# Pre-norm graph attention layer with adjacency mask and residual output

A Trainium2 kernel in raw Bass, and a series of changes to it. Each change is traced through the code, then its result is given.

For each of 8 batches the kernel normalises x, applies relu, forms q, k and v, runs masked softmax attention over 1024 nodes with 8 heads, and adds the projected result to x. A batch is 64 units of one head by 128 query rows, in four chunks of 16; scores run three units ahead, and a four-slot `ring` carries each unit from masked scores through `Exp` and division to the transposes. TensorE does products and transposes, VectorE masks and takes row minima, ScalarE does `Relu` and `Exp`, Pool divides, and SP loads x, spreads the split q and k over partitions and stores the output. Each engine has its own in-order stream, and counting semaphores that only rise order the engines among each other. Operands of the next batch are prepared inside the current one at the steps listed in `PREP`.

## The reference

~~~python
import numpy as np
import jax
import jax.numpy as jnp
def _softmax(x, axis=-1):
    return jax.nn.softmax(x, axis=axis)
def _gelu(x):
    return jax.nn.gelu(x, approximate=True)
def _silu(x):
    return jax.nn.silu(x)
def _sigmoid(x):
    return jax.nn.sigmoid(x)
def _layernorm(x, axis=-1, eps=1e-05):
    m = jnp.mean(x, axis=axis, keepdims=True)
    v = jnp.var(x, axis=axis, keepdims=True)
    return (x - m) / jnp.sqrt(v + eps)
def _scatter_add(tgt, idx, src, axis=0):
    return tgt.at[idx].add(src)
def _segment_sum(src, seg, n):
    return jax.ops.segment_sum(src, seg, n)
kernel_name = 'mk_adj_preln_d1_adj_r2_7eca2c'
def setup_inputs(seed: int=0):
    np.random.seed(seed)
    _w = jnp.asarray
    def _rec_inputs():
        import jax
        import jax.numpy as jnp
        _gk = jax.random.key(seed)
        x = -0.0002928 + 1 * jax.random.normal(jax.random.fold_in(_gk, 1), (8, 1024, 256), jnp.float32)
        _a = jax.random.bernoulli(jax.random.fold_in(_gk, 2), 0.00390625, (1024, 1024))
        _af = _a.astype(jnp.float32)
        adj = _af
        return (x, adj)
    x, adj = _rec_inputs()
    def _L0_gnn_setup():
        import jax, jax.numpy as jnp
        import numpy as np
        B, N, D, H = (4, 1024, 256, 8)
        HD = D // H
        key = jax.random.key(seed)
        ks = jax.random.split(key, 10)
        x = jax.random.normal(ks[0], (B, N, D), dtype=jnp.float32)
        adj = (jax.random.uniform(ks[1], (N, N)) < 0.1).astype(jnp.float32)
        s = 1.0 / np.sqrt(D)
        Wq = jax.random.normal(ks[2], (D, D), dtype=jnp.float32) * s
        Wk = jax.random.normal(ks[3], (D, D), dtype=jnp.float32) * s
        Wv = jax.random.normal(ks[4], (D, D), dtype=jnp.float32) * s
        Wo = jax.random.normal(ks[5], (D, D), dtype=jnp.float32) * s
        bq = jnp.zeros((D,), jnp.float32)
        bk = jnp.zeros((D,), jnp.float32)
        bv = jnp.zeros((D,), jnp.float32)
        bo = jnp.zeros((D,), jnp.float32)
        return {'x': x, 'adj': adj, 'Wq': Wq, 'bq': bq, 'Wk': Wk, 'bk': bk, 'Wv': Wv, 'bv': bv, 'Wo': Wo, 'bo': bo}
    _L0_gnn_all = _L0_gnn_setup()
    _L0_gnn_in = {k: v for k, v in _L0_gnn_all.items() if k in ('Wq', 'bq', 'Wk', 'bk', 'Wv', 'bv', 'Wo', 'bo')}
    del _L0_gnn_all
    return {'x': x, 'adj': adj, 'L0_gnn_Wq': _L0_gnn_in['Wq'], 'L0_gnn_bq': _L0_gnn_in['bq'], 'L0_gnn_Wk': _L0_gnn_in['Wk'], 'L0_gnn_bk': _L0_gnn_in['bk'], 'L0_gnn_Wv': _L0_gnn_in['Wv'], 'L0_gnn_bv': _L0_gnn_in['bv'], 'L0_gnn_Wo': _L0_gnn_in['Wo'], 'L0_gnn_bo': _L0_gnn_in['bo']}
def reference(x, adj, L0_gnn_Wq, L0_gnn_bq, L0_gnn_Wk, L0_gnn_bk, L0_gnn_Wv, L0_gnn_bv, L0_gnn_Wo, L0_gnn_bo):
    import jax
    import jax.numpy as jnp
    def _L0_gnn_ref(x, adj, Wq, bq, Wk, bk, Wv, bv, Wo, bo):
        import jax, jax.numpy as jnp
        import numpy as np
        B, N, D, H = (4, 1024, 256, 8)
        HD = D // H
        b, n, d = x.shape
        q = (x @ Wq + bq).reshape(b, n, H, HD)
        k = (x @ Wk + bk).reshape(b, n, H, HD)
        v = (x @ Wv + bv).reshape(b, n, H, HD)
        scores = jnp.einsum('bqhd,bkhd->bhqk', q, k) / jnp.sqrt(jnp.float32(HD))
        scores = scores + (1.0 - adj)[None, None, :, :] * -1000000000.0
        attn = jax.nn.softmax(scores, axis=-1)
        out = jnp.einsum('bhqk,bkhd->bqhd', attn, v).reshape(b, n, d)
        return out @ Wo + bo
    h = jnp.maximum(_layernorm(x, axis=-1), 0.0)
    x = x + _L0_gnn_ref(h, adj, L0_gnn_Wq, L0_gnn_bq, L0_gnn_Wk, L0_gnn_bk, L0_gnn_Wv, L0_gnn_bv, L0_gnn_Wo, L0_gnn_bo)
    return x
_drawn_inputs = setup_inputs
def setup_inputs(seed=0):
    import zlib
    import numpy as np
    out = dict(_drawn_inputs(seed))
    spreads = {'L0_gnn_bq': (0.0, 0.664),
     'L0_gnn_bk': (0.0, 0.8),
     'L0_gnn_bv': (0.0, 0.1),
     'L0_gnn_bo': (0.0, 0.1)}
    factors = {}
    for name, (base, spread) in spreads.items():
        noise = np.random.default_rng([zlib.crc32(name.encode()), seed]).standard_normal(out[name].shape)
        drawn = base * np.exp(spread * noise) if base else spread * noise
        out[name] = jnp.asarray(drawn.astype(out[name].dtype))
    for name, factor in factors.items():
        out[name] = (out[name] * factor).astype(out[name].dtype)
    return out
~~~

## The kernel

This version passes the check below.

~~~python
from contextlib import ExitStack
import concourse.bass as bass
from concourse import mybir
F32 = mybir.dt.float32
F32R = mybir.dt.float32r
ALU = mybir.AluOpType
ACT = mybir.ActivationFunctionType
P = 128
DMA = 16
def graph_attention(nc, x, adj, Wq, bq, Wk, bk, Wv, bv, Wo, bo, out):
    B, N, D = x.shape
    HD = 32
    HG = P // HD
    G = D // P
    TILES = N // P
    QH = 512
    HALVES = N // QH
    QT = QH // P
    CHUNKS = G * HALVES
    CU = HG * QT
    U = CHUNKS * CU
    QUARTERS = N // 256
    AHEAD = 3
    RING = AHEAD + 1
    SCALE = -float(HD) ** -0.5
    REP = 4 * HG * DMA
    PREP = [("q", 1, 0, 0), ("k", (1, 0), 4, 0), ("v", (1, 0), 5, 0), ("v", (1, 1), 6, 0), ("k", (1, 1), 8, 0),
            ("q", 2, 14, 0), ("q", 3, 30, 0),
            ("h", 0, 32, 1), ("h", 1, 33, 1), ("h", 2, 40, 1), ("h", 3, 41, 1),
            ("k", (0, 0), 42, 1), ("v", (0, 0), 43, 1), ("v", (0, 1), 44, 1), ("k", (0, 1), 46, 1),
            ("o", (0, 0), 49, 0), ("o", (0, 1), 50, 0), ("q", 0, 52, 1),
            ("o", (1, 0), U, 0), ("o", (1, 1), U, 0)]
    FIRST = [("h", 0), ("h", 1), ("h", 2), ("h", 3), ("k", (0, 0)), ("k", (0, 1)),
             ("v", (0, 0)), ("v", (0, 1)), ("q", 0)]
    STATS_AT = {18: 0, 20: 1, 35: 2, 37: 3}
    NTH = {"h": {q: q + 1 for q in range(QUARTERS)},
           "qk": {("k", (0, 0)): 1, ("k", (0, 1)): 2, ("q", 0): 3, ("q", 1): 4, ("k", (1, 0)): 5, ("k", (1, 1)): 6,
                  ("q", 2): 7, ("q", 3): 8},
           "v": {(0, 0): 1, (0, 1): 2, (1, 0): 3, (1, 1): 4},
           "o": {(0, 0): 1, (0, 1): 2, (1, 0): 3, (1, 1): 4}}
    OPERANDS_FOR_CHUNK = [3, 4, 7, 8]
    def nth(b, what, arg):
        if what in "qk":
            return 8 * b + NTH["qk"][(what, arg)]
        return 4 * b + NTH[what][arg]
    def prep_at(s, last):
        return [(w, a, n) for w, a, at, n in PREP if at == s and not (last and n)]
    def wait_apart(eng, semaphore, value):
        eng.wait_ge(semaphore, value)
        eng.sem_inc(wait_passed, 1)
    with ExitStack() as ctx:
        def sb(name, shape, dt=F32):
            return ctx.enter_context(nc.sbuf_tensor(name, shape, dt))
        def ps(name, shape):
            return ctx.enter_context(nc.psum_tensor(name, shape, F32))
        def sem(name):
            return ctx.enter_context(nc.semaphore(name))
        mask = sb("mask", [P, TILES, N])
        k4 = [sb(f"k4_{g}", [P, HG, N], F32R) for g in range(G)]
        q4 = [sb(f"q4_{i}", [P, HG, QH], F32R) for i in range(2)]
        split_hi = sb("split_hi", [P, QH], F32R)
        split_lo = sb("split_lo", [P, QH], F32R)
        v_sb = [sb(f"v_{g}", [P, TILES, P]) for g in range(G)]
        ring = sb("ring", [P, RING, N])
        probs_t = sb("probs_t", [P, HG, TILES, QH])
        xh = sb("xh", [P, 2, 2, D])
        h_t = sb("h_t", [P, G, N])
        attn_t = sb("attn_t", [P, HALVES + 1, QH])
        res = sb("res", [P, 2, 2, D])
        wq_sb, wk_sb, wv_sb, wo_sb = (sb(n, [P, G, D]) for n in ("wq_sb", "wk_sb", "wv_sb", "wo_sb"))
        bq_sb, bk_sb = sb("bq_sb", [P, G]), sb("bk_sb", [P, G])
        bv_sb, bo_sb = sb("bv_sb", [P, D]), sb("bo_sb", [P, D])
        ident = sb("ident", [P, P])
        rowmin, rowsum, rowinv = (sb(n, [P, RING]) for n in ("rowmin", "rowsum", "rowinv"))
        stats = sb("stats", [P, 2, 6])
        moments = sb("moments", [P, 2, 2])
        var_eps, rstd, minus_half = (sb(n, [P, 2]) for n in ("var_eps", "rstd", "minus_half"))
        scores = [ps(f"scores_{i}", [P, N]) for i in range(2)]
        block_t = [ps(f"block_t_{i}", [P, QT * P]) for i in range(2)]
        attn = ps("attn", [P, QH])
        prep = ps("prep", [P, QH])
        adj_loaded = [sem(f"adj_loaded_{i}") for i in range(TILES)]
        wk_loaded, wq_loaded, wv_loaded, wo_loaded = (sem(f"w{n}_loaded") for n in "kqvo")
        biases_loaded = sem("biases_loaded")
        x_loaded = [sem(f"x_loaded_{i}") for i in range(2)]
        res_loaded = [sem(f"res_loaded_{i}") for i in range(2)]
        y_stored = [sem(f"y_stored_{i}") for i in range(2)]
        ident_zeroed, ident_ready = sem("ident_zeroed"), sem("ident_ready")
        half_ready, mask_ready, wq_scaled = sem("half_ready"), sem("mask_ready"), sem("wq_scaled")
        bn_done, aggr_done, var_ready, rstd_ready = (sem(n) for n in ("bn_done", "aggr_done", "var_ready", "rstd_ready"))
        xn_ready = sem("xn_ready")
        product = {"h": sem("h_product"), "qk": sem("qk_product"), "v": sem("v_product"), "o": sem("o_product")}
        h_ready, hi_ready, split_ready, v_ready, y_ready = (
            sem(n) for n in ("h_ready", "hi_ready", "split_ready", "v_ready", "y_ready"))
        spread_done = sem("spread_done")
        res_biased = sem("res_biased")
        scores_ready = sem("scores_ready")
        masked_ready = sem("masked_ready")
        exp_ready = sem("exp_ready")
        inv_ready = sem("inv_ready")
        probs_ready = sem("probs_ready")
        block_ready = [sem(f"block_ready_{i}") for i in range(2)]
        block_taken = [sem(f"block_taken_{i}") for i in range(2)]
        half_used = [sem(f"half_used_{i}") for i in range(2)]
        attn_taken = sem("attn_taken")
        wait_passed = sem("wait_passed")
        def unit(u):
            return u // (HALVES * CU), u // CU % HALVES, u // QT % HG, u % QT
        def quarter_view(t, b, q):
            return t[b, q * 256:(q + 1) * 256, :].rearrange("(t p) d -> p t d", p=P)
        block = ctx.enter_context(nc.Block())
        @block.sync
        def _(sp):
            def spread(b, what, arg, first=False):
                wait_apart(sp, split_ready, nth(b, what, arg))
                if not first:
                    back = CU * (arg - 1) if what == "q" else HALVES * CU * (arg[0] - 1)
                    wait_apart(sp, scores_ready, U * b + back)
                for j in range(HG):
                    for r in range(4):
                        if what == "k":
                            part = (split_hi, split_hi, split_lo, split_lo)[r]
                            dst = k4[arg[0]][r * HD:(r + 1) * HD, j, arg[1] * QH:(arg[1] + 1) * QH]
                        else:
                            part = (split_hi, split_lo)[r % 2]
                            dst = q4[arg % 2][r * HD:(r + 1) * HD, j, :]
                        sp.dma_start(dst.bitcast(F32), part[j * HD:(j + 1) * HD, :].bitcast(F32)).then_inc(spread_done, DMA)
            def load_x(b, q):
                sp.dma_start(xh[:, q % 2, :, :], quarter_view(x, b, q)).then_inc(x_loaded[q % 2], DMA)
            def load_res(b, half):
                for p in range(2):
                    wait_apart(sp, y_stored[p], DMA * (2 * b + half))
                    sp.dma_start(res[:, p, :, :], quarter_view(x, b, 2 * half + p)).then_inc(res_loaded[p], DMA)
            def store_y(b, half):
                for p in range(2):
                    wait_apart(sp, y_ready, nth(b, "o", (half, p)))
                    sp.dma_start(quarter_view(out, b, 2 * half + p), res[:, p, :, :]).then_inc(y_stored[p], DMA)
            load_x(0, 0)
            load_x(0, 1)
            for v, t in ((bq, bq_sb), (bk, bk_sb)):
                sp.dma_start(t[:, :], v.rearrange("(g p) -> p g", p=P),
                             allow_slow_non_contiguous=True).then_inc(biases_loaded, DMA)
            for v, t in ((bv, bv_sb), (bo, bo_sb)):
                sp.dma_start(t[:, :], v.partition_broadcast(P)).then_inc(biases_loaded, DMA)
            for q in (2, 3):
                wait_apart(sp, product["h"], nth(0, "h", q - 2))
                load_x(0, q)
            for what, arg in FIRST:
                if what in "qk":
                    spread(0, what, arg, first=True)
            def batch(b, last):
                spread(b, "q", 1)
                spread(b, "k", (1, 0))
                spread(b, "k", (1, 1))
                if not last:
                    wait_apart(sp, product["h"], nth(b, "h", QUARTERS - 1))
                    load_x(b + 1, 0)
                    load_x(b + 1, 1)
                spread(b, "q", 2)
                load_res(b, 0)
                spread(b, "q", 3)
                if not last:
                    for q in (2, 3):
                        wait_apart(sp, product["h"], nth(b + 1, "h", q - 2))
                        load_x(b + 1, q)
                    spread(b + 1, "k", (0, 0))
                    spread(b + 1, "k", (0, 1))
                store_y(b, 0)
                load_res(b, 1)
                if not last:
                    spread(b + 1, "q", 0)
                store_y(b, 1)
            with sp.Fori(0, B - 1) as b:
                batch(b, False)
            batch(B - 1, True)
            for p in range(2):
                sp.wait_ge(y_stored[p], DMA * 2 * B)
        @block.tensor
        def _(pe):
            def prep_product(b, what, arg):
                if what == "h":
                    pe.wait_ge(xn_ready, nth(b, "h", arg))
                    for c in range(G):
                        for t in range(2):
                            mm = pe.transpose(prep[:, (2 * c + t) * P:(2 * c + t + 1) * P],
                                              xh[:, arg % 2, t, c * P:(c + 1) * P], ident[:, :])
                    mm.then_inc(product["h"], 1)
                elif what in "qk":
                    g, half = divmod(arg, HALVES) if what == "q" else arg
                    w = wq_sb if what == "q" else wk_sb
                    for c in range(G):
                        mm = pe.matmul(prep[:, :], w[:, c, g * P:(g + 1) * P], h_t[:, c, half * QH:(half + 1) * QH],
                                       start=(c == 0), stop=(c == G - 1))
                    mm.then_inc(product["qk"], 1)
                elif what == "v":
                    g, half = arg
                    for t in range(QT):
                        at = half * QH + t * P
                        for c in range(G):
                            mm = pe.matmul(prep[:, t * P:(t + 1) * P], h_t[:, c, at:at + P],
                                           wv_sb[:, c, g * P:(g + 1) * P], start=(c == 0), stop=(c == G - 1))
                    mm.then_inc(product["v"], 1)
                else:
                    half, pair = arg
                    pe.wait_ge(attn_taken, CHUNKS * b + HALVES + half + 1)
                    for t in range(2):
                        at = (2 * pair + t) * P
                        for g in range(G):
                            mm = pe.matmul(prep[:, t * D:(t + 1) * D], attn_t[:, half if g == 0 else HALVES, at:at + P],
                                           wo_sb[:, g, :], start=(g == 0), stop=(g == G - 1))
                    mm.then_inc(product["o"], 1)
            def prep_bank_free(b, what, arg):
                free = {"h": h_ready, "q": split_ready, "k": split_ready, "v": v_ready, "o": y_ready}[what]
                pe.wait_ge(free, nth(b, what, arg))
            def score(b, u, first=False):
                g, half, j, qt = unit(u)
                if u % CU == 0:
                    pe.wait_ge(spread_done, REP * (8 * b + OPERANDS_FOR_CHUNK[u // CU]))
                if not (first and u < 2):
                    pe.wait_ge(masked_ready, U * b + u - 1)
                for n in range(N // QH):
                    mm = pe.matmul(scores[u % 2][:, n * QH:(n + 1) * QH], q4[half][:, j, qt * P:(qt + 1) * P],
                                   k4[g][:, j, n * QH:(n + 1) * QH], start=True, stop=True)
                mm.then_inc(scores_ready, 1)
            def transposes(b, u):
                pe.wait_ge(probs_ready, U * b + u + 1)
                for i in range(2):
                    pe.wait_ge(block_taken[i], U * b + u)
                    for t in range(QT):
                        at = (i * QT + t) * P
                        mm = pe.transpose(block_t[i][:, t * P:(t + 1) * P], ring[:, u % RING, at:at + P], ident[:, :])
                    mm.then_inc(block_ready[i], 1)
            def attend(b, c):
                for i in range(2):
                    pe.wait_ge(block_taken[i], U * b + CU * (c + 1))
                pe.wait_ge(v_ready, nth(b, "v", (c // HALVES, 1)))
                pe.wait_ge(attn_taken, CHUNKS * b + c)
                for kt in range(TILES):
                    for j in range(HG):
                        mm = pe.matmul(attn[j * HD:(j + 1) * HD, :], v_sb[c // HALVES][:, kt, j * HD:(j + 1) * HD],
                                       probs_t[:, j, kt, :], start=(kt == 0), stop=(kt == TILES - 1))
                    if kt % QT == QT - 1:
                        mm.then_inc(half_used[kt // QT], 1)
            pe.wait_ge(ident_ready, 1)
            for n, (what, arg) in enumerate(FIRST):
                if n > 0:
                    prep_bank_free(0, *FIRST[n - 1])
                if (what, arg) == ("k", (0, 0)):
                    pe.wait_ge(wk_loaded, DMA)
                if (what, arg) == ("v", (0, 0)):
                    pe.wait_ge(wv_loaded, DMA)
                if (what, arg) == ("q", 0):
                    pe.wait_ge(wq_scaled, 1)
                prep_product(0, what, arg)
            pe.wait_ge(wo_loaded, DMA)
            for u in range(AHEAD):
                score(0, u, first=True)
            def batch(b, last):
                before = None
                for s in range(U):
                    if s + AHEAD < U:
                        score(b, s + AHEAD)
                    elif s < U - 1 and not last:
                        score(b + 1, s + AHEAD - U)
                    for what, arg, n in prep_at(s, last):
                        if before is None:
                            prep_bank_free(b, "q", 0)
                            pe.wait_ge(y_ready, 4 * b)
                        else:
                            prep_bank_free(*before)
                        before = (b + n, what, arg)
                        prep_product(*before)
                    if s % CU == 0 and s > 0:
                        attend(b, s // CU - 1)
                    transposes(b, s)
                if not last:
                    score(b + 1, AHEAD - 1)
                attend(b, CHUNKS - 1)
                for what, arg, n in prep_at(U, last):
                    prep_bank_free(*before)
                    before = (b, what, arg)
                    prep_product(*before)
            with pe.Fori(0, B - 1) as b:
                batch(b, False)
            batch(B - 1, True)
        @block.vector
        def _(dve):
            def moments_of(b, q):
                dve.wait_ge(x_loaded[q % 2], DMA * (2 * b + q // 2 + 1))
                for t in range(2):
                    bn = dve.bn_stats(stats[:, t, :], xh[:, q % 2, t, :])
                bn.then_inc(bn_done, 1)
                wait_apart(dve, bn_done, nth(b, "h", q))
                for t in range(2):
                    aggr = dve.bn_aggr(moments[:, t, :], stats[:, t, :])
                aggr.then_inc(aggr_done, 1)
                dve.wait_ge(aggr_done, nth(b, "h", q))
                dve.tensor_scalar(var_eps[:, :], moments[:, :, 1], 1e-5, None, ALU.add).then_inc(var_ready, 1)
            def normalise_x(b, q):
                dve.wait_ge(rstd_ready, nth(b, "h", q))
                for t in range(2):
                    ts = dve.tensor_scalar(xh[:, q % 2, t, :], xh[:, q % 2, t, :], moments[:, t, 0:1], rstd[:, t:t + 1],
                                           ALU.subtract, ALU.mult)
                ts.then_inc(xn_ready, 1)
            def prep_out(b, what, arg, first=False):
                if what in "qk":
                    g = arg // HALVES if what == "q" else arg[0]
                    dve.wait_ge(hi_ready, nth(b, what, arg))
                    dve.scalar_tensor_tensor(out=split_lo[:, :], in0=prep[:, :],
                                             scalar=(bq_sb if what == "q" else bk_sb)[:, g:g + 1],
                                             in1=split_hi[:, :].bitcast(F32),
                                             op0=ALU.add, op1=ALU.subtract).then_inc(split_ready, 1)
                elif what == "v":
                    g, half = arg
                    dve.wait_ge(product["v"], nth(b, what, arg))
                    if not first:
                        dve.wait_ge(half_used[1], CHUNKS * b + HALVES * (g - 1))
                    bias = bv_sb[:, g * P:(g + 1) * P].unsqueeze(1).broadcast_to([P, QT, P])
                    dve.tensor_tensor(v_sb[g][:, half * QT:(half + 1) * QT, :],
                                      prep[:, :].rearrange("p (t n) -> p t n", n=P), bias, ALU.add).then_inc(v_ready, 1)
                elif what == "o":
                    half, pair = arg
                    dve.wait_ge(product["o"], nth(b, what, arg))
                    dve.wait_ge(res_biased, nth(b, what, arg))
                    dve.tensor_tensor(res[:, pair, :, :], prep[:, :].rearrange("p (t n) -> p t n", n=D),
                                      res[:, pair, :, :], ALU.add).then_inc(y_ready, 1)
            def mask_and_min(b, u, first=False):
                g, half, j, qt = unit(u)
                dve.wait_ge(mask_ready, half * QT + qt + 1)
                if not first:
                    dve.wait_ge(block_ready[1], U * b + u + 1 - RING)
                wait_apart(dve, scores_ready, U * b + u + 1)
                slot = u % RING
                dve.tensor_tensor_reduce(ring[:, slot, :], scores[u % 2][:, :], mask[:, half * QT + qt, :], 1.0, 3.4e38,
                                         ALU.add, ALU.min, rowmin[:, slot:slot + 1]).then_inc(masked_ready, 1)
            def invert_sum(b, u):
                dve.wait_ge(exp_ready, U * b + u + 1)
                slot = u % RING
                dve.reciprocal(rowinv[:, slot:slot + 1], rowsum[:, slot:slot + 1]).then_inc(inv_ready, 1)
            def take_block(b, u):
                g, half, j, qt = unit(u)
                dve.wait_ge(block_ready[0], U * b + u + 1)
                if u % CU == 0:
                    dve.wait_ge(half_used[0], CHUNKS * b + u // CU)
                dve.tensor_copy(probs_t[:, j, 0:QT, qt * P:(qt + 1) * P],
                                block_t[0][:, :].rearrange("p (t n) -> p t n", n=P)).then_inc(block_taken[0], 1)
            for q in range(QUARTERS):
                moments_of(0, q)
                normalise_x(0, q)
            dve.wait_ge(wq_loaded, DMA)
            dve.wait_ge(biases_loaded, 4 * DMA)
            dve.tensor_scalar(bq_sb[:, :], bq_sb[:, :], SCALE, None, ALU.mult)
            dve.tensor_scalar(wq_sb[:, :, :], wq_sb[:, :, :], SCALE, None, ALU.mult).then_inc(wq_scaled, 1)
            dve.wait_ge(wq_scaled, 1)
            for what, arg in FIRST:
                prep_out(0, what, arg, first=True)
            for u in range(AHEAD):
                mask_and_min(0, u, first=True)
            for u in range(AHEAD - 1):
                invert_sum(0, u)
            def batch(b, last):
                for s in range(U):
                    if s == U - 1:
                        take_block(b, s)
                    for at, todo in ((s + AHEAD, mask_and_min), (s + AHEAD - 1, invert_sum)):
                        if at < U:
                            todo(b, at)
                        elif not last:
                            todo(b + 1, at - U)
                    if s < U - 1:
                        take_block(b, s)
                    for what, arg, n in prep_at(s, last):
                        prep_out(b + n, what, arg)
                    if not last:
                        if s in STATS_AT:
                            moments_of(b + 1, STATS_AT[s])
                        if s - 1 in STATS_AT:
                            normalise_x(b + 1, STATS_AT[s - 1])
                for what, arg, n in prep_at(U, last):
                    prep_out(b, what, arg)
            with dve.Fori(0, B - 1) as b:
                batch(b, False)
            batch(B - 1, True)
        @block.scalar
        def _(act):
            def prep_out(b, what, arg, first=False):
                if what == "h":
                    act.wait_ge(product["h"], nth(b, what, arg))
                    act.activation(h_t[:, :, arg * 256:(arg + 1) * 256], prep[:, :].rearrange("p (c n) -> p c n", c=G),
                                   ACT.Relu).then_inc(h_ready, 1)
                elif what in "qk":
                    g = arg // HALVES if what == "q" else arg[0]
                    act.wait_ge(product["qk"], nth(b, what, arg))
                    if not (first and nth(0, what, arg) == 1):
                        act.wait_ge(spread_done, REP * (nth(b, what, arg) - 1))
                    act.activation(split_hi[:, :], prep[:, :], ACT.Identity,
                                   bias=(bq_sb if what == "q" else bk_sb)[:, g:g + 1]).then_inc(hi_ready, 1)
            def exponential(b, u):
                act.wait_ge(masked_ready, U * b + u + 1)
                slot = u % RING
                act.activation(ring[:, slot, :], ring[:, slot, :], ACT.Exp, bias=rowmin[:, slot:slot + 1], scale=-1.0,
                               accum_out=rowsum[:, slot:slot + 1]).then_inc(exp_ready, 1)
            def take_block(b, u):
                g, half, j, qt = unit(u)
                act.wait_ge(block_ready[1], U * b + u + 1)
                if u % CU == 0:
                    act.wait_ge(half_used[1], CHUNKS * b + u // CU)
                act.copy(probs_t[:, j, QT:TILES, qt * P:(qt + 1) * P],
                         block_t[1][:, :].rearrange("p (t n) -> p t n", n=P)).then_inc(block_taken[1], 1)
            def take_attn(b, c):
                act.wait_ge(half_used[1], CHUNKS * b + c + 1)
                act.copy(attn_t[:, min(c, HALVES), :], attn[:, :]).then_inc(attn_taken, 1)
            for i in range(TILES):
                act.dma_start(mask[:, i, :], adj[i * P:(i + 1) * P, :]).then_inc(adj_loaded[i], DMA)
            for n, (what, arg) in enumerate(FIRST):
                if n == QUARTERS:
                    act.wait_ge(biases_loaded, 4 * DMA)
                    act.wait_ge(wq_scaled, 1)
                prep_out(0, what, arg, first=True)
            for u in range(AHEAD):
                exponential(0, u)
            def batch(b, last):
                for s in range(U):
                    busy = s % CU == 0 or prep_at(s, last)
                    if not busy:
                        take_block(b, s)
                    if s + AHEAD < U:
                        exponential(b, s + AHEAD)
                    elif not last:
                        exponential(b + 1, s + AHEAD - U)
                    for what, arg, n in prep_at(s, last):
                        prep_out(b + n, what, arg)
                    if s % CU == 0 and s > 0:
                        take_attn(b, s // CU - 1)
                    if busy:
                        take_block(b, s)
                take_attn(b, CHUNKS - 1)
            with act.Fori(0, B - 1) as b:
                batch(b, False)
            batch(B - 1, True)
        @block.gpsimd
        def _(pool):
            def root(b, q):
                pool.wait_ge(var_ready, nth(b, "h", q))
                pool.tensor_tensor(rstd[:, :], var_eps[:, :], minus_half[:, :], ALU.pow).then_inc(rstd_ready, 1)
            def divide(b, u):
                wait_apart(pool, inv_ready, U * b + u + 1)
                slot = u % RING
                pool.tensor_scalar(ring[:, slot, :], ring[:, slot, :], rowinv[:, slot:slot + 1], 1.0,
                                   ALU.mult, ALU.mult).then_inc(probs_ready, 1)
            def bias_res(b, half):
                for p in range(2):
                    pool.wait_ge(res_loaded[p], DMA * (2 * b + half + 1))
                    bias = bo_sb[:, :].unsqueeze(1).broadcast_to([P, 2, D])
                    pool.tensor_tensor(res[:, p, :, :], res[:, p, :, :], bias, ALU.add).then_inc(res_biased, 1)
            for w, t, loaded in ((Wk, wk_sb, wk_loaded), (Wq, wq_sb, wq_loaded), (Wv, wv_sb, wv_loaded),
                                 (Wo, wo_sb, wo_loaded)):
                pool.dma_start(t[:, :, :], w.rearrange("(c p) n -> p c n", p=P)).then_inc(loaded, DMA)
            pool.memset(minus_half[:, :], -0.5).then_inc(half_ready, 1)
            pool.memset(ident[:, :], 0.0).then_inc(ident_zeroed, 1)
            pool.wait_ge(ident_zeroed, 1)
            pool.affine_select(out=ident[:, :], in_=ident[:, :], compare_op=ALU.not_equal, fill=1.0, base=0,
                               pattern=[[-1, P]], channel_multiplier=1).then_inc(ident_ready, 1)
            pool.wait_ge(half_ready, 1)
            for q in range(QUARTERS):
                root(0, q)
            for i in range(TILES):
                pool.wait_ge(adj_loaded[i], DMA)
                pool.tensor_scalar(mask[:, i, :], mask[:, i, :], -1.0, -1e9, ALU.add, ALU.mult).then_inc(mask_ready, 1)
            pool.wait_ge(biases_loaded, 4 * DMA)
            def batch(b, last):
                for u in range(U):
                    divide(b, u)
                    at = u - AHEAD + 1
                    if at in STATS_AT and not last:
                        root(b + 1, STATS_AT[at])
                    if u in (3 * CU - 6, U - 6):
                        bias_res(b, u // (3 * CU))
            with pool.Fori(0, B - 1) as b:
                batch(b, False)
            batch(B - 1, True)
_INS = ["x", "adj", "L0_gnn_Wq", "L0_gnn_bq", "L0_gnn_Wk", "L0_gnn_bk", "L0_gnn_Wv", "L0_gnn_bv", "L0_gnn_Wo", "L0_gnn_bo"]
def kernel(**inputs):
    import numpy as _np
    import concourse.bacc as _bacc
    from concourse import mybir as _mybir
    from concourse.bass_utils import run_bass_kernel_spmd as _run
    nc = _bacc.Bacc("TRN2", target_bir_lowering=False, num_devices=1)
    arrays, args = {}, []
    for name in _INS:
        a = _np.ascontiguousarray(inputs[name])
        arrays[f"in_{name}_dram"] = a
        args.append(nc.dram_tensor(f"in_{name}_dram", a.shape, _mybir.dt.from_np(a.dtype), kind="ExternalInput").ap())
    shape = arrays["in_x_dram"].shape
    args.append(nc.dram_tensor("out_0_dram", shape, _mybir.dt.float32, kind="ExternalOutput").ap())
    graph_attention(nc, *args)
    r = _run(nc, [arrays], core_ids=[0])
    return r.results[0]["out_0_dram"]
~~~

## The check

Each version is built for the chip and then run in the instruction-level simulator with its race detector on. The run must end, and the outputs must be finite and agree with the reference within bounds. A version can fail by a data race (a PSUM bank conflict among them), a semaphore race, a deadlock, NaN or inf, wrong values, a read of memory that it has not written, or a refusal by the build. The simulator fills memory that was never written with NaN and refuses most reads of bytes that still belong to an earlier tile.

## Change 1, to the kernel above

~~~diff
--- before.py
+++ after.py
@@ -112,10 +112,10 @@
         @block.sync
         def _(sp):
             def spread(b, what, arg, first=False):
-                wait_apart(sp, split_ready, nth(b, what, arg))
+                sp.wait_ge(split_ready, nth(b, what, arg))
                 if not first:
                     back = CU * (arg - 1) if what == "q" else HALVES * CU * (arg[0] - 1)
-                    wait_apart(sp, scores_ready, U * b + back)
+                    sp.wait_ge(scores_ready, U * b + back)
                 for j in range(HG):
                     for r in range(4):
                         if what == "k":
@@ -124,7 +124,7 @@
                         else:
                             part = (split_hi, split_lo)[r % 2]
                             dst = q4[arg % 2][r * HD:(r + 1) * HD, j, :]
-                        sp.dma_start(dst.bitcast(F32), part[j * HD:(j + 1) * HD, :].bitcast(F32)).then_inc(spread_done, DMA)
+                        sp.dma_start(dst, part[j * HD:(j + 1) * HD, :]).then_inc(spread_done, DMA)
             def load_x(b, q):
                 sp.dma_start(xh[:, q % 2, :, :], quarter_view(x, b, q)).then_inc(x_loaded[q % 2], DMA)
             def load_res(b, half):
~~~

In `spread`, both `wait_apart` calls become plain `sp.wait_ge` calls, and the copies into `k4` and `q4` name source and destination as float32r instead of viewing both as `F32`. Two things are to be checked: whether the waits on `split_ready` and `scores_ready` both hold back the first copy, and whether `sp.dma_start` accepts the float32r operands as a plain copy.

`spread` issues sixteen copies, four `j` by four `r`, below its waits in SP's own stream. `split_ready` rises by one at each `scalar_tensor_tensor` that writes `split_lo` from the finished `split_hi`, and `nth` numbers these pieces 8 per batch. `scores_ready` counts scored units, and `U * b + back` is the count at the last unit that read the old operand. A DMA's waits are served on the issuing sequencer before dispatch, so two waits in a row both hold back the first copy.

`split_hi`, `split_lo`, `k4` and `q4` are declared `F32R`, and the `.bitcast(F32)` on both sides is gone. The first `spread` call takes ("k", (0, 0)); at `j` 0 and `r` 0 it copies `split_hi[0:32, :]` into `k4[0][0:32, 0, 0:512]`. The Trainium skill, page "DMA: Bandwidth & Descriptors", states that a float32r source is read as float32, so a float32r destination always casts, and that a casting DMA must come from GpSimd. This copy is issued from SP, so equal type names do not make it plain, and the build refuses `sp.dma_start(dst, part[j * HD:(j + 1) * HD, :])`.

Verdict: the build refuses it.

Result: the version was refused by the build.

~~~text
ValueError: only gpsimd can initiate dmas that cast (dtypes that differ, or float32r to float32r), but attempted to cast in_=AP(tensor=SBTensorHandle(name='split_hi', shape=VecI64([128, 512]), dtype=dt.float32r, base_partition=0, manual_sbuf_range=None, manual_base_name=None, donated_from=None), offset=0, ap=[[512, 32], [1, 512]], const_val=None, runtime_checks=(), dep_tracking_offset=None) to out=AP(tensor=SBTensorHandle(name='k4_0', shape=VecI64([128, 4, 1024]), dtype=dt.float32r, base_partition=0, manual_sbuf_range=None, manual_base_name=None, donated_from=None), offset=0, ap=[[4096, 32], [1, 512]], const_val=None, runtime_checks=(), dep_tracking_offset=None)
  line 496, in kernel: graph_attention(nc, *args)
  line 112, in graph_attention: @block.sync
  line 150, in _: spread(0, what, arg, first=True)
[cut]
~~~

## Change 2, to the kernel above

~~~diff
--- before.py
+++ after.py
@@ -45,9 +45,9 @@
         return 4 * b + NTH[what][arg]
     def prep_at(s, last):
         return [(w, a, n) for w, a, at, n in PREP if at == s and not (last and n)]
-    def wait_apart(eng, semaphore, value):
+    def wait_apart(eng, semaphore, value, least=1):
         eng.wait_ge(semaphore, value)
-        eng.sem_inc(wait_passed, 1)
+        eng.wait_ge(semaphore, least)
     with ExitStack() as ctx:
         def sb(name, shape, dt=F32):
             return ctx.enter_context(nc.sbuf_tensor(name, shape, dt))
@@ -103,7 +103,6 @@
         block_taken = [sem(f"block_taken_{i}") for i in range(2)]
         half_used = [sem(f"half_used_{i}") for i in range(2)]
         attn_taken = sem("attn_taken")
-        wait_passed = sem("wait_passed")
         def unit(u):
             return u // (HALVES * CU), u // CU % HALVES, u // QT % HG, u % QT
         def quarter_view(t, b, q):
@@ -129,7 +128,7 @@
                 sp.dma_start(xh[:, q % 2, :, :], quarter_view(x, b, q)).then_inc(x_loaded[q % 2], DMA)
             def load_res(b, half):
                 for p in range(2):
-                    wait_apart(sp, y_stored[p], DMA * (2 * b + half))
+                    wait_apart(sp, y_stored[p], DMA * (2 * b + half), 0)
                     sp.dma_start(res[:, p, :, :], quarter_view(x, b, 2 * half + p)).then_inc(res_loaded[p], DMA)
             def store_y(b, half):
                 for p in range(2):
@@ -326,10 +325,10 @@
                                       res[:, pair, :, :], ALU.add).then_inc(y_ready, 1)
             def mask_and_min(b, u, first=False):
                 g, half, j, qt = unit(u)
-                dve.wait_ge(mask_ready, half * QT + qt + 1)
+                dve.wait_ge(scores_ready, U * b + u + 1)
                 if not first:
                     dve.wait_ge(block_ready[1], U * b + u + 1 - RING)
-                wait_apart(dve, scores_ready, U * b + u + 1)
+                dve.wait_ge(mask_ready, half * QT + qt + 1)
                 slot = u % RING
                 dve.tensor_tensor_reduce(ring[:, slot, :], scores[u % 2][:, :], mask[:, half * QT + qt, :], 1.0, 3.4e38,
                                          ALU.add, ALU.min, rowmin[:, slot:slot + 1]).then_inc(masked_ready, 1)
~~~

`wait_apart` now follows its wait with a second wait on the same semaphore, for `least`, in place of the `wait_passed` increment, and `mask_and_min` waits on `scores_ready` first and `mask_ready` last. Two things are to be checked: whether every `least` is reached wherever `value` can be zero, and whether `tensor_tensor_reduce` stays behind all the waits in `mask_and_min`.

With b = 0, `back` is 0 for ("q", 1), ("k", (1, 0)) and ("k", (1, 1)), so these `spread` calls wait on `scores_ready` for 0 and then for the default 1. `load_res(0, 0)` waits for 16 * 0 and then for the 0 it passes. `score(0, 0)` supplies the first `scores_ready` count; it needs `spread_done` at 256 * 3 = 768. The three opening spreads of `FIRST` give that, sixteen copies of 16 each, and SP issues them ahead of `batch`. Count 1 therefore arrives without any spread that waits for it.

In `mask_and_min`, `scores_ready` at 64b + u + 1, `block_ready[1]` at 64b + u - 3 and `mask_ready` at `half * QT + qt + 1` all stand ahead of `tensor_tensor_reduce` in the vector stream. The counts only rise, so passing all three in either order leaves all three true. Nothing else stands between the three waits, and the mask tiles come from Pool's opening loop, so waiting on `scores_ready` first closes no circle.

Verdict: it passes the check.

Result: the version passed the check.

## Change 3, to the kernel above

~~~diff
--- before.py
+++ after.py
@@ -290,7 +290,7 @@
                 for t in range(2):
                     bn = dve.bn_stats(stats[:, t, :], xh[:, q % 2, t, :])
                 bn.then_inc(bn_done, 1)
-                wait_apart(dve, bn_done, nth(b, "h", q))
+                dve.wait_ge(bn_done, nth(b, "h", q))
                 for t in range(2):
                     aggr = dve.bn_aggr(moments[:, t, :], stats[:, t, :])
                 aggr.then_inc(aggr_done, 1)
@@ -326,10 +326,11 @@
                                       res[:, pair, :, :], ALU.add).then_inc(y_ready, 1)
             def mask_and_min(b, u, first=False):
                 g, half, j, qt = unit(u)
-                dve.wait_ge(mask_ready, half * QT + qt + 1)
+                if g == 0 and j == 0:
+                    dve.wait_ge(mask_ready, half * QT + qt + 1)
+                dve.wait_ge(scores_ready, U * b + u + 1)
                 if not first:
                     dve.wait_ge(block_ready[1], U * b + u + 1 - RING)
-                wait_apart(dve, scores_ready, U * b + u + 1)
                 slot = u % RING
                 dve.tensor_tensor_reduce(ring[:, slot, :], scores[u % 2][:, :], mask[:, half * QT + qt, :], 1.0, 3.4e38,
                                          ALU.add, ALU.min, rowmin[:, slot:slot + 1]).then_inc(masked_ready, 1)
~~~

The waits on `bn_done` and `scores_ready` become plain `dve.wait_ge` calls, the latter now before `block_ready[1]`, and `mask_ready` is awaited only where `g` and `j` are zero. Two things are to be checked: whether those units precede every other use of each `mask` tile, and whether `bn_aggr` and `tensor_tensor_reduce` still start only after all the counts they need.

`unit(u)` gives `g` 0 and `j` 0 for u 0 to 3, with `half` 0, and for u 16 to 19, with `half` 1. Those eight units use `mask` tiles 0 to 7 and wait for `mask_ready` 1 to 8. Pool adds one per tile at the `tensor_scalar` that finishes it, and each of its cores takes instructions in order, so count i + 1 covers tile i. The vector engine calls `mask_and_min` in rising u: units 4 to 15 follow the waits for tiles 0 to 3, and units from 20 on follow all eight. The tiles are filled once, ahead of `batch`, so every later use finds its tile finished.

In `moments_of` the second `bn_stats` raises `bn_done`, and the wait for 4b + q + 1 stands directly ahead of the first `bn_aggr`. VectorE's queue is strict FIFO, so that count covers both rows of `stats`. `scores_ready` at 64b + u + 1 covers both matmuls into `scores[u % 2]`, and `block_ready[1]` at 64b + u - 3 covers the transposes that read ring slot u % 4 for unit u - 4. Both waits precede `tensor_tensor_reduce`.

Verdict: it passes the check.

Result: the version passed the check.

## Change 4, on top of change 2

~~~diff
--- before.py
+++ after.py
@@ -46,8 +46,8 @@
     def prep_at(s, last):
         return [(w, a, n) for w, a, at, n in PREP if at == s and not (last and n)]
     def wait_apart(eng, semaphore, value, least=1):
+        eng.wait_ge(semaphore, least)
         eng.wait_ge(semaphore, value)
-        eng.wait_ge(semaphore, least)
     with ExitStack() as ctx:
         def sb(name, shape, dt=F32):
             return ctx.enter_context(nc.sbuf_tensor(name, shape, dt))
@@ -325,10 +325,10 @@
                                       res[:, pair, :, :], ALU.add).then_inc(y_ready, 1)
             def mask_and_min(b, u, first=False):
                 g, half, j, qt = unit(u)
+                dve.wait_ge(mask_ready, half * QT + qt + 1)
                 dve.wait_ge(scores_ready, U * b + u + 1)
                 if not first:
                     dve.wait_ge(block_ready[1], U * b + u + 1 - RING)
-                dve.wait_ge(mask_ready, half * QT + qt + 1)
                 slot = u % RING
                 dve.tensor_tensor_reduce(ring[:, slot, :], scores[u % 2][:, :], mask[:, half * QT + qt, :], 1.0, 3.4e38,
                                          ALU.add, ALU.min, rowmin[:, slot:slot + 1]).then_inc(masked_ready, 1)
@@ -411,10 +411,9 @@
                 act.copy(attn_t[:, min(c, HALVES), :], attn[:, :]).then_inc(attn_taken, 1)
             for i in range(TILES):
                 act.dma_start(mask[:, i, :], adj[i * P:(i + 1) * P, :]).then_inc(adj_loaded[i], DMA)
-            for n, (what, arg) in enumerate(FIRST):
-                if n == QUARTERS:
-                    act.wait_ge(biases_loaded, 4 * DMA)
-                    act.wait_ge(wq_scaled, 1)
+            act.wait_ge(biases_loaded, 4 * DMA)
+            act.wait_ge(wq_scaled, 1)
+            for what, arg in FIRST:
                 prep_out(0, what, arg, first=True)
             for u in range(AHEAD):
                 exponential(0, u)
~~~

`wait_apart` now waits for `least` before `value`, `mask_and_min` waits on `mask_ready` first, and the scalar engine waits on `biases_loaded` and `wq_scaled` before its first `prep_out`. Two things are to be checked: whether every `least` is reached where `value` can be zero, and whether `wq_scaled` can be incremented before the scalar engine has incremented `h_ready`.

`least` is 1 except in `load_res`, which passes 0. `value` is 0 at b = 0 for the spreads of ("q", 1), ("k", (1, 0)) and ("k", (1, 1)); `score(0, 0)`, which brings `scores_ready` to 1, needs no spread but the opening three. Two waits on one rising count ask the same in either order, as do the three waits in `mask_and_min`.

`wq_scaled` is raised by the vector engine after its loop over four quarters. SP loads quarters 0 and 1, PE transposes quarter 0, `product["h"]` becomes 1 and SP loads quarter 2. `load_x(0, 3)` needs `product["h"]` at 2. PE transposes quarter 1 only after `prep_bank_free(0, "h", 0)`, which needs `h_ready` at 1. `h_ready` comes from the scalar engine's `prep_out`, now behind `act.wait_ge(wq_scaled, 1)`; in the version it starts from, the four `Relu` calls preceded that wait.

`moments_of(0, 3)` needs `x_loaded[1]` at 32 and one load has given 16. The vector engine waits for SP, SP for PE, PE for the scalar engine and the scalar engine for the vector engine: a closed circle.

Verdict: it deadlocks.

Result: the version deadlocked.

~~~text
DeadlockException: Deadlock detected!
simulate(): machine quiescent with 16 timeline(s) still parked — deadlock:
  core 0 I-3079: parked on SemWait { wait: SyncWait { sync_type: semaphore, id: 114, ant_name: Some("x_loaded_1"), wait_mode: sem_ge_imm, wait_value: Some(32), wait_reg: None }, receive_overhead_ns: 7 }
  core 0 I-3080: parked on DeviceAcquire { device: Engine { engine: DVE, component: WAIT_STAGE }, role: OTHER, parts: DeviceParts { mask: 65535, mode: 0 } }
  core 0 I-3082: parked on DeviceAcquire { device: Engine { engine: DVE, component: WAIT_STAGE }, role: OTHER, parts: DeviceParts { mask: 65535, mode: 0 } }
  core 0 I-4467: parked on SemWait { wait: SyncWait { sync_type: semaphore, id: 123, ant_name: Some("wq_scaled"), wait_mode: sem_ge_imm, wait_value: Some(1), wait_reg: None }, receive_overhead_ns: 4 }
[cut]
~~~

## Change 5, to the kernel above

~~~diff
--- before.py
+++ after.py
@@ -112,10 +112,10 @@
         @block.sync
         def _(sp):
             def spread(b, what, arg, first=False):
-                wait_apart(sp, split_ready, nth(b, what, arg))
+                sp.wait_ge(split_ready, nth(b, what, arg))
                 if not first:
                     back = CU * (arg - 1) if what == "q" else HALVES * CU * (arg[0] - 1)
-                    wait_apart(sp, scores_ready, U * b + back)
+                    sp.wait_ge(scores_ready, U * b + back)
                 for j in range(HG):
                     for r in range(4):
                         if what == "k":
@@ -129,7 +129,7 @@
                 sp.dma_start(xh[:, q % 2, :, :], quarter_view(x, b, q)).then_inc(x_loaded[q % 2], DMA)
             def load_res(b, half):
                 for p in range(2):
-                    wait_apart(sp, y_stored[p], DMA * (2 * b + half))
+                    sp.wait_ge(y_stored[p], DMA * (2 * b + half))
                     sp.dma_start(res[:, p, :, :], quarter_view(x, b, 2 * half + p)).then_inc(res_loaded[p], DMA)
             def store_y(b, half):
                 for p in range(2):
~~~

In `spread` and `load_res`, the waits on `split_ready`, `scores_ready` and `y_stored` become plain `sp.wait_ge` calls, with no `wait_passed` increment after them. Two things are to be checked: whether the two adjacent waits in `spread` both hold back the copies into `k4` and `q4`, and whether `load_res` writes `res` only after the earlier store of that pair has landed.

`split_ready` at `nth(b, what, arg)` means that `split_hi` and `split_lo` hold this piece. `scores_ready` guards the old operand. For ("q", arg) the buffer `q4[arg % 2]` was read by chunk arg - 2, whose last unit brings the count to 64b + 16 * (arg - 1), which is `U * b + back`. For ("k", (1, half)) the last readers of `k4[1]` belong to the previous batch, count 64b with `back` 0; for `k4[0]` of batch b + 1 they are chunks 0 and 1 of batch b, count 64b + 32. SP serves both waits in order before it dispatches the first of sixteen copies, so neither buffer is overwritten early.

Each pair p of `res` is stored twice per batch, 16 counts a store on `y_stored[p]`. Ahead of `load_res(b, half)` there are 2b + `half` stores of that pair, and the wait is for 16 * (2b + half). The Trainium skill, page "DMA: Bandwidth & Descriptors", states that the full increment means the data has landed. Each later store follows a load that waited for all earlier ones, so one store at a time feeds the count, and the load writes a pair whose store is complete.

Verdict: it passes the check.

Result: the version passed the check.
